# A change to a kernel

A Trainium2 kernel in raw Bass for eight cores. Each change is traced through the code before it is run; then its result is given, and at the end why.

## The inputs

From the reference program:

~~~python
kernel_name = 'mk_recurrent_d1_jaxref_2048_569d60'
~~~

The reference program's inputs, by name, type and shape, before any split over the cores:

~~~text
L0_attn_x: float32 [4, 2048, 2048]
L0_attn_mask: float32 [2, 1, 2048, 2048]
L0_attn_freqs_cos: float32 [16, 32]
L0_attn_freqs_sin: float32 [16, 32]
L0_attn_w_cq: float32 [2048, 1536]
L0_attn_q_norm_w: float32 [1536]
L0_attn_w_dq_nope: float32 [1536, 2048]
L0_attn_w_dq_rope: float32 [1536, 1024]
L0_attn_w_ckv: float32 [2048, 512]
L0_attn_kv_norm_w: float32 [512]
L0_attn_w_dk_nope: float32 [512, 2048]
L0_attn_w_dv: float32 [512, 2048]
L0_attn_w_k_rope: float32 [2048, 64]
L0_attn_w_proj: float32 [2048, 2048]
L0_ffn_W1: float32 [8192, 2048]
L0_ffn_W2: float32 [2048, 8192]
~~~

## The kernel

This version passes the check below. Parts that the changes do not touch are left out, as marked.

~~~python
import numpy as np
import concourse.bass as bass
import concourse.mybir as mybir
from concourse.bass_utils import run_bass_kernel_spmd
F32 = mybir.dt.float32
BF16 = mybir.dt.bfloat16
AF = mybir.ActivationFunctionType
ALU = mybir.AluOpType
AX = mybir.AxisListType
B, S, D = 4, 2048, 2048
H, D_NOPE, D_ROPE, D_V = 16, 128, 64, 128
R_Q, R_KV = 1536, 512
D_FF = 8192
EPS = 1e-5
D_QK = D_NOPE + D_ROPE
V_SCALE = float(np.float32(1.0) / np.sqrt(np.float32(H * D_V)))
QMAX, QMIN = 32767.0, -32768.0
MAGIC = 12582912.0
NEG = -1.0e30
OWN = [[0, 3, 4, 7, 8, 11, 12, 15],
       [1, 2, 5, 6, 9, 10, 13, 14]]
def build_program():
    nc = bass.Bass("TRN2", target_bir_lowering=False)
    x_d = nc.dram_tensor("xall", [S, D], F32, kind="ExternalInput")
    cst_d = nc.dram_tensor("consts", [128, 676], F32, kind="ExternalInput")
    w_ckv_d = nc.dram_tensor("wckv", [128, 4 * 2048], F32, kind="ExternalInput")
    w_kr_d = nc.dram_tensor("wkr", [128, 16 * 128], F32, kind="ExternalInput")
    w_cq_d = nc.dram_tensor("wcq", [12, 128, 2048], F32, kind="ExternalInput")
    w_dq_d = nc.dram_tensor("wdq", [24, 128, 1536], F32, kind="ExternalInput")
    w_dk_d = nc.dram_tensor("wdk", [H, 128, 512], F32, kind="ExternalInput")
    w_dv_d = nc.dram_tensor("wdv", [H, 128, 512], F32, kind="ExternalInput")
    w_pr_d = nc.dram_tensor("wpr", [4, 16, 128, 512], F32, kind="ExternalInput")
    w1_d = nc.dram_tensor("w1", [64, 128, 2048], F32, kind="ExternalInput")
    w2_d = nc.dram_tensor("w2", [64, 128, 2048], F32, kind="ExternalInput")
    out_d = nc.dram_tensor("out", [8 * 128, D], F32, kind="ExternalOutput")
    nkv_d = nc.dram_tensor("nkvD", [2, 4, 128, S], BF16)
    kr_d = nc.dram_tensor("krD", [2, 128, S], BF16)
    q_d = nc.dram_tensor("qD", [2, H, 128, 1024], BF16)
    qr_d = nc.dram_tensor("qrD", [H, 128, 1024], BF16)
    g_d = nc.dram_tensor("gD", [8, 4, 128, 512], F32)
    o_d = nc.dram_tensor("oD", [2, H, 128, 1024], BF16)
    heap = nc.alloc_sbuf_tensor("heap", [128, 53120], F32)
    heapb = heap[:, :].bitcast(BF16)
    banks = [nc.alloc_psum_tensor("pb%d" % i, [128, 512], F32) for i in range(8)]
    def f(c0, n, p0=0, p1=128):
        return heap[p0:p1, c0:c0 + n]
    def b(c0, n, p0=0, p1=128):
        return heapb[p0:p1, c0:c0 + n]
    C_IN = 0
    ident, ones = f(0, 128), f(128, 128)
    gq, gkv = (lambda m: f(640 + m, 1)), (lambda m: f(652 + m, 1))
    cos_t, sin_t = f(656, 8), f(664, 8)
    eps_c, epsq_c, magic_c = f(672, 1), f(673, 1), f(674, 1)
    identb = b(2 * 680, 128)
    maskb = b(2 * 744, 384)
    r2_t, r2_tmp = f(936, 8), f(1136, 8)
    r2 = lambda p: f(936 + p, 1)
    st_bn = lambda u, c: f(944 + 40 * (u % 2) + 6 * c, 6)
    st_bn4 = lambda u: f(944 + 40 * (u % 2), 24)
    st_mv = lambda u, k, n=1: f(944 + 40 * (u % 2) + 24 + k, n)
    st_u = lambda u: f(944 + 40 * (u % 2) + 26, 1)
    st_mr = lambda u: f(944 + 40 * (u % 2) + 27, 1)
    mx_t = lambda u, c, n=1: f(1040 + 16 * (u % 2) + c, n)
    nm_t = lambda u: f(1040 + 16 * (u % 2) + 4, 1)
    den_t = lambda u, c, n=1: f(1040 + 16 * (u % 2) + 5 + c, n)
    rc_t = lambda u: f(1040 + 16 * (u % 2) + 9, 1)
    XN, Z = 1152, 17536
    def xn(lo, kc, c0, n):
        return b(2 * XN + 16384 * lo + 1024 * kc + c0, n)
    def xt(g, lo, kc, n=256):
        return b(2 * Z + 8192 * (g % 2) + 4096 * lo + 256 * kc, n)
    x_t = lambda u, c0=0, n=2048: f(Z + 8192 + 2048 * (u % 2) + c0, n)
    xn_t = lambda u, c0=0, n=2048: f(Z + 12288 + 2048 * (u % 2) + c0, n)
    ckv_w = lambda lo, mc, kc, n=128: b(2 * (Z + 16384) + 8192 * lo + 2048 * mc + 128 * kc, n)
    kr_w = lambda lo, kc, n=128: b(2 * (Z + 24576) + 2048 * lo + 128 * kc, n)
    nkvf = lambda g, c0=0, n=1024: f(Z + 26624 + 1024 * (g % 2) + c0, n)
    sq_t = lambda c0, n: f(Z + 28672 + c0, n)
    ssum_t, rk_t = f(Z + 29696, 256), f(Z + 29952, 256)
    nk_st = lambda lo: b(2 * (Z + 30208) + 1024 * lo, 1024)
    kr_st = lambda lo: b(2 * (Z + 31232) + 256 * lo, 256)
    wf_a = lambda k, n: f(Z + 31488 + 1024 * (k % 2), n)
    nq = lambda lo, mc, c0, n: b(2 * Z + 12288 * lo + 1024 * mc + c0, n)
    cq_w = lambda lo, mc, kc, n=128: b(2 * (Z + (33536, 12288)[mc % 2]) + 2048 * lo + 128 * kc, n)
    sqt = lambda n2: f(Z + 14336 + 512 * (n2 % 2), 512)
    sqacc = lambda hf: f(Z + 15360 + 512 * hf, 512)
    rqb = lambda hf: f(Z + 29696 + 512 * hf, 512)
    dq_w = lambda lo, t, kc, n=128: b(2 * (Z + 16384 + 1536 * (t % 3)) + 1536 * lo + 128 * kc, n)
    qf_t = lambda n3, p0=0, p1=128: f(Z + 20992 + 512 * (n3 % 2), 512, p0, p1)
    qn_st = lambda k, lo, c0, n: b(2 * (Z + 22016 + 1024 * k) + 1024 * lo + c0, n)
    qr_st = lambda k, c0, n, p0=0, p1=128: b(2 * (Z + 24064) + 1024 * k + c0, n, p0, p1)
    w1_t = lambda c, kc, n=128: b(2 * (Z + 25088) + 2048 * (c % 4) + 128 * kc, n)
    w2_t = lambda q, kc, n=512: b(2 * (Z + 12288) + 2048 * (q % 4) + 512 * kc, n)
    acc_t = lambda tt, nt: f(Z + 2048 * tt + (0 if tt < 6 else 4096) + 512 * nt, 512)
    a_t = lambda c, lo, c0, n: b(2 * (Z + (20480, 29184)[(c // 4) % 2] + 1024 * (c % 4)) + 1024 * lo + c0, n)
    rb_t = lambda i: f(Z + 33280 + 512 * (i % 4), 512)
# ... lines 96 to 109 left out
    PW = [17408 + 512 * i for i in range(6)] + [33280 + 512 * i for i in range(4)] + \
        [25088 + 512 * i for i in range(8)] + [20480 + 512 * i for i in range(8)]
    pr_w = lambda n, lo, c0=0, w=512: b(2 * (Z + PW[n % 26]) + 512 * lo + c0, w)
    o_t = lambda h, lo, c0, n: b(2 * (XN + 1024 * h if h < 8 else Z + 1024 * h) + 1024 * lo + c0, n)
    gt = lambda o: f(XN + 8192 + 512 * (o % 4), 512)
    xr = lambda o: f(XN + 10240 + 512 * (o % 4), 512)
    y_t = lambda o: f(XN + 13312 + 512 * (o % 4), 512)
    def sem(name):
        return nc.alloc_semaphore(name="s_" + name)
    def sems(names):
        return [sem(n) for n in names.split()]
    cst_ld, cb_done, r2_done = sems("cst_ld cb_done r2_done")
    wf_ld = sems("wf_ld0 wf_ld1")
    wh_ld = sems("wh_ld0 wh_ld1 wh_ld2 wh_ld3")
    wsub = sem("wsub")
    x_ld = sems("x_ld0 x_ld1")
    bn_d, agg_d, sq_d, rec_d, mr_d, xn_d, tp, thi, tlo = sems("bn agg sqrt rec mr xn tp thi tlo")
    c_mm, c_cp, c_sq, ssa, ssb, ss_mm, rkq, rkr, nkn, nk_hi, nk_lo, kr_hi, kr_lo = \
        sems("c_mm c_cp c_sq ssa ssb ss_mm rkq rkr nkn nk_hi nk_lo kr_hi kr_lo")
    nk_out, kr_out = sems("nk_out kr_out")
    q_mm, q_hi, q_sq, q_lo, q_ac, rq_mm, rqq, rqr = sems("q_mm q_hi q_sq q_lo q_ac rq_mm rqq rqr")
    d_mm, qf_cp, d_hi, d_lo = sems("d_mm qf_cp d_hi d_lo")
    qn_out = sems("qn_out0 qn_out1")
    qr_out = sem("qr_out")
    w1_ld, w2_ld = sems("w1_ld0 w1_ld1 w1_ld2 w1_ld3"), sems("w2_ld0 w2_ld1 w2_ld2 w2_ld3")
    f1_mm, t_d, r1_d, r2_d, ge_d, a_hi, a_lo, f2_mm, acc_d, si_d, g_out = \
        sems("f1_mm t_d r1_d r2_d ge_d a_hi a_lo f2_mm acc_d si_d g_out")
    nkv_ld = sem("nkv_ld")
    q_ld = sems("q_ld0 q_ld1")
    kv_mm, kv_hi, kv_lo = sems("kv_mm kv_hi kv_lo")
    s_mm, mx_d, nm_d, e_d, den_d, rc_d, p_hi, p_lo = sems("s_mm mx_d nm_d e_d den_d rc_d p_hi p_lo")
    tr = [sems("trA0 trA1"), sems("trB0 trB1")]
    pv_mm, o_hi, o_lo = sems("pv_mm o_hi o_lo")
    o_out = sems("o_out0 o_out1")
    o_ld = [sem("o_ld%d" % h) for h in range(H)]
    pr_kc, p_mm, ym_d, yx_d = sems("pr_kc p_mm ym_d yx_d")
    gx_ld, y_out = sems("gx_ld0 gx_ld1 gx_ld2 gx_ld3"), sems("y_out0 y_out1 y_out2 y_out3")
    WJ = []
    for mc in range(4):
        for hf in range(2):
            c0 = 2048 * mc + 1024 * hf
            WJ.append((w_ckv_d[:, c0:c0 + 1024], wf_a(len(WJ), 1024),
                       ckv_w(0, mc, 8 * hf, 1024), ckv_w(1, mc, 8 * hf, 1024)))
    for hf in range(2):
        WJ.append((w_kr_d[:, 1024 * hf:1024 * (hf + 1)], wf_a(len(WJ), 1024),
                   kr_w(0, 8 * hf, 1024), kr_w(1, 8 * hf, 1024)))
    J_CQ = len(WJ)
    for mc in range(12):
        for hf in range(2):
            WJ.append((w_cq_d[mc][:, 1024 * hf:1024 * (hf + 1)], wf_a(len(WJ), 1024),
                       cq_w(0, mc, 8 * hf, 1024), cq_w(1, mc, 8 * hf, 1024)))
    J_DQ = len(WJ)
    for t in range(24):
        for hf in range(2):
            WJ.append((w_dq_d[t][:, 768 * hf:768 * (hf + 1)], wf_a(len(WJ), 768),
                       dq_w(0, t, 6 * hf, 768), dq_w(1, t, 6 * hf, 768)))
    J_KV = len(WJ)
    for h in range(H):
        WJ.append((w_dk_d[h], wf_b(len(WJ)), dk_w(h, 0, 0, 512), dk_w(h, 1, 0, 512)))
        WJ.append((w_dv_d[h], wf_b(len(WJ)), dv_w(h, 0, 0, 512), dv_w(h, 1, 0, 512)))
    J_PR = len(WJ)
    for n in range(64):
        WJ.append((w_pr_d[n // 16, n % 16], wf_b(len(WJ)), pr_w(n, 0), pr_w(n, 1)))
    def wload(e, k):
        if k >= 2:
            e.wait_ge(wsub, k - 1)
        e.dma_start(out=WJ[k][1], in_=WJ[k][0]).then_inc(wf_ld[k % 2], 16)
    def wcast(e, k):
        e.dma_start(out=WJ[k][2], in_=WJ[k][0]).then_inc(wh_ld[k % 4], 16)
    def wlow(e, k):
        e.wait_ge(wf_ld[k % 2], 16 * (k // 2 + 1))
        e.wait_ge(wh_ld[k % 4], 16 * (k // 4 + 1))
        e.tensor_tensor(WJ[k][3], WJ[k][1], WJ[k][2], ALU.subtract).then_inc(wsub, 1)
    CH, CHUNKS, CH_PREV = [], [], []
    bank_user = {}
    for h in range(H):
        for i in range(8):
            w = 128 * (i + 1)
            if i < 4:
                parts = [(4 + i % 2, w, 0, 0), (6 + i % 2, w, 1024, w)]
            else:
                parts = [(4, 512, 0, 0), (5, w - 512, 512, 512),
                         (6, 512, 1024, w), (7, w - 512, 1536, w + 512)]
            CH.append(len(CHUNKS))
            for part in parts:
                CH_PREV.append(bank_user.get(part[0], -1))
                bank_user[part[0]] = len(CHUNKS)
                CHUNKS.append(part)
    CH.append(len(CHUNKS))
    def kv_items(h, i):
        if i < 2:
            return [(False, h, 2 * i + j, 4 + 8 * h + 2 * i + j) for j in range(2)]
        if i >= 4 and h + 1 < H:
            return [(True, h + 1, i - 4, 4 + 8 * h + i)]
        return []
    K0 = [(True, 0, j, j) for j in range(4)]
    def pv_steps(h, i):
        if i in (2, 3) and h:
            return [(h - 1, 1, i - 2)]
        if i == 6:
            return [(h, 0, 0), (h, 0, 1)]
        return []
    def pv_end(h, g):
        return 2 * h + g + 1
    def piece_done(e, n):
        if n % 16 < 15:
            e.wait_ge(pr_kc, 15 * (n // 16) + n % 16 + 1)
        else:
            e.wait_ge(p_mm, 8 * (n // 16 + 1))
    def c_bank_free(e, n):
        g, m = n // 5, n % 5
        if m < 4:
            e.wait_ge(c_cp, 4 * g + m + 1)
        else:
            e.wait_ge(kr_lo, g + 1)
    def sync_prog(e):
        e.dma_start(out=f(C_IN, 676), in_=cst_d[:, :]).then_inc(cst_ld, 16)
        def x_load(u):
            if u >= 2:
                e.wait_ge(xn_d, u - 1)
            e.dma_start(out=x_t(u), in_=x_d[128 * u:128 * (u + 1), :]).then_inc(x_ld[u % 2], 16)
        x_load(0)
        wload(e, 0)
        wload(e, 1)
        x_load(1)
        for u in range(2, 16):
            if u < 7:
                wload(e, 2 * u - 2)
                wload(e, 2 * u - 1)
            x_load(u)
        for k in range(J_CQ + 2, J_KV):
            wload(e, k)
        e.wait_ge(f1_mm, 128)
        e.wait_ge(nk_out, 32 * 8)
        e.wait_ge(kr_out, 32 * 8)
        for lo in range(2):
            for kc in range(4):
                e.dma_start(out=nkv(lo, kc, 0, 2048), in_=nkv_d[lo, kc]).then_inc(nkv_ld, 16)
        for lo in range(2):
            e.dma_start(out=krr(lo, 0, 2048), in_=kr_d[lo]).then_inc(nkv_ld, 16)
        def q_load(h):
            if h >= 2:
                e.wait_ge(s_mm, CH[8 * (h - 1)])
            ld = q_ld[h % 2]
            for lo in range(2):
                e.dma_start(out=q_t(h, lo, 0, 1024), in_=q_d[lo, h]).then_inc(ld, 16)
            e.dma_start(out=qr_t(h, 0, 1024), in_=qr_d[h]).then_inc(ld, 16)
# ... lines 257 to 259 left out
        for k in range(J_KV, J_KV + 2):
            wload(e, k)
        q_load(0)
        q_load(1)
# ... lines 264 to 266 left out
        for k in range(J_KV + 2, J_KV + 4):
            wload(e, k)
        e.wait_ge(g_out, 16 * 32)
        for h in range(H):
            for i in range(8):
                u = 8 * h + i
                w = 128 * (i + 1)
                grp, q0 = i // 4, 128 * (i % 4)
                pt = ptb if grp else pta
                ld = tr[grp][i % 2]
                if h and i % 4 == 0:
# ... lines 278 to 292 left out
        for h in range(H):
# ... lines 294 to 297 left out
            if h == 15:
                for n in range(15, 18):
                    wload(e, J_PR + n)
            e.wait_ge(o_out[0], 32 * (h + 1))
            e.wait_ge(o_out[1], 32 * (h + 1))
            for lo in range(2):
                e.dma_start(out=o_t(h, lo, 0, 1024), in_=o_d[lo, h]).then_inc(o_ld[h], 16)
            if h < 15:
                wload(e, J_PR + h)
        e.wait_ge(s_mm, CH[-1])
        def gx_load(o):
            nt, tt = o // 8, o % 8
            if o >= 4:
                e.wait_ge(yx_d, o - 3)
            e.dma_start(out=gt(o), in_=g_d[tt, nt]).then_inc(gx_ld[o % 4], 16)
            e.dma_start(out=xr(o), in_=x_d[128 * tt:128 * (tt + 1), 512 * nt:512 * (nt + 1)]).then_inc(gx_ld[o % 4], 16)
        for n in range(18, 26):
            wload(e, J_PR + n)
        for o in range(4):
            gx_load(o)
        for nt in range(4):
            for n in range(26 + 16 * nt, min(64, 26 + 16 * (nt + 1))):
                wload(e, J_PR + n)
            for tt in range(8):
                o = 8 * nt + tt
                e.wait_ge(yx_d, o + 1)
                e.dma_start(out=out_d[128 * tt:128 * (tt + 1), 512 * nt:512 * (nt + 1)],
                            in_=y_t(o)).then_inc(y_out[o % 4], 16)
                if o + 4 < 32:
                    gx_load(o + 4)
        for j in range(4):
            e.wait_ge(y_out[j], 16 * 8)
    def gpsimd_prog(e):
        wcast(e, 0)
        wcast(e, 1)
        for k in range(2, J_CQ):
            wcast(e, k)
            wlow(e, k - 2)
        def a1_store(g):
            e.wait_ge(nk_hi, g + 1)
            e.dma_start(out=nkv_d[0][:, :, 256 * g:256 * (g + 1)].rearrange("m p t -> p m t"),
                        in_=nk_st(0).rearrange("p (m t) -> p m t", t=256)).then_inc(nk_out, 16)
            e.wait_ge(nk_lo, g + 1)
            e.dma_start(out=nkv_d[1][:, :, 256 * g:256 * (g + 1)].rearrange("m p t -> p m t"),
                        in_=nk_st(1).rearrange("p (m t) -> p m t", t=256)).then_inc(nk_out, 16)
            e.wait_ge(kr_lo, g + 1)
            for lo in range(2):
                e.dma_start(out=kr_d[lo][:, 256 * g:256 * (g + 1)], in_=kr_st(lo)).then_inc(kr_out, 16)
        wcast(e, J_CQ)
        wlow(e, J_CQ - 2)
        wcast(e, J_CQ + 1)
        wlow(e, J_CQ - 1)
        wlow(e, J_CQ)
        wlow(e, J_CQ + 1)
        for g in range(7):
            a1_store(g)
        e.wait_ge(tp, 60)
        wcast(e, J_CQ + 2)
        wcast(e, J_CQ + 3)
        wlow(e, J_CQ + 2)
        wlow(e, J_CQ + 3)
        a1_store(7)
        for mc in range(12):
            if mc + 2 < 12:
                e.wait_ge(q_mm, 2 * (mc + 1))
                for j in range(2):
                    wcast(e, J_CQ + 2 * (mc + 2) + j)
            elif mc == 10:
                for j in range(2):
                    wcast(e, J_DQ + j)
            for hf in range(2):
                n2 = 2 * mc + hf
                e.wait_ge(q_sq, n2 + 1)
                if mc == 0:
                    e.tensor_copy(sqacc(hf), sqt(n2)).then_inc(q_ac, 1)
                else:
                    e.wait_ge(q_ac, n2 - 1)
                    e.tensor_tensor(sqacc(hf), sqacc(hf), sqt(n2), ALU.add).then_inc(q_ac, 1)
            if mc + 2 < 12:
                for j in range(2):
                    wlow(e, J_CQ + 2 * (mc + 2) + j)
            elif mc == 10:
                wlow(e, J_DQ)
                wlow(e, J_DQ + 1)
        for t in range(1, 3):
            for j in range(2):
                wcast(e, J_DQ + 2 * t + j)
            for j in range(2):
                wlow(e, J_DQ + 2 * t + j)
        for t in range(24):
            p, k = t // 3, t % 3
            if t + 3 < 24:
                e.wait_ge(d_mm, 2 * (t + 1))
                for j in range(2):
                    wcast(e, J_DQ + 2 * (t + 3) + j)
                for j in range(2):
                    wlow(e, J_DQ + 2 * (t + 3) + j)
            else:
                if t == 21:
# ... lines 397 to 408 left out
        def low(c):
            for hf in range(2):
                i = 2 * c + hf
                e.wait_ge(a_hi, i + 1)
                e.tensor_tensor(a_t(c, 1, 512 * hf, 512), rb_t(i), a_t(c, 0, 512 * hf, 512),
                                ALU.subtract).then_inc(a_lo, 1)
        for c in range(64):
            low(c)
# ... lines 417 to 428 left out
        def o_store(h, g):
            i = 2 * h + g
            e.wait_ge(o_lo, i + 1)
            for lo in range(2):
                e.dma_start(out=o_d[lo, h][:, 512 * g:512 * (g + 1)], in_=o_st(i, lo)).then_inc(o_out[g], 16)
# ... lines 434 to 453 left out
        def piece(n):
            if n == 10:
                e.wait_ge(s_mm, CH[-1])
            if n == 18:
                e.wait_ge(pv_mm, 32)
            if n >= 26:
                piece_done(e, n - 26)
            wcast(e, J_PR + n)
        for n in range(18):
            piece(n)
            if n:
                wlow(e, J_PR + n - 1)
        o_store(15, 1)
        wlow(e, J_PR + 17)
        for n in range(18, 26):
            piece(n)
            wlow(e, J_PR + n)
        for nt in range(4):
            for n in range(26 + 16 * nt, min(64, 26 + 16 * (nt + 1))):
                piece(n)
                wlow(e, J_PR + n)
            for tt in range(8):
                o = 8 * nt + tt
                e.wait_ge(ym_d, o + 1)
                e.tensor_tensor(y_t(o), y_t(o), xr(o), ALU.add).then_inc(yx_d, 1)
    def w1_load(e, c):
        if c >= 4:
            e.wait_ge(f1_mm, 2 * (c - 3))
        elif c == 0:
            e.wait_ge(nk_lo, 8)
        e.dma_start(out=w1_t(c, 0, 2048), in_=w1_d[c]).then_inc(w1_ld[c % 4], 16)
    def w2_load(e, q):
        if q >= 4:
            e.wait_ge(f2_mm, 8 * (q - 3))
        e.dma_start(out=w2_t(q, 0, 2048), in_=w2_d[q]).then_inc(w2_ld[q % 4], 16)
    def tensor_prog(e):
        def mm3(o, wh, wl, xh, xl, first, last):
            e.matmul(o, wh, xh, start=first, stop=False)
            e.matmul(o, wh, xl, start=False, stop=False)
            return e.matmul(o, wl, xh, start=False, stop=last)
        def T(u):
            e.wait_ge(xn_d, u + 1)
            for c in range(4):
                qd = 4 * u + c
                if qd >= 3:
                    e.wait_ge(tlo, qd - 2)
                for q in range(4):
                    i = e.transpose(banks[qd % 3][:, 128 * q:128 * (q + 1)],
                                    xn_t(u, 512 * c + 128 * q, 128), ident)
                i.then_inc(tp, 1)
        def C(g, m):
            n = 5 * g + m
            if m == 0:
                e.wait_ge(tlo, 8 * (g + 1))
            if g == 0:
                e.wait_ge(wsub, 2 * (m + 1))
            if n >= 4:
                c_bank_free(e, n - 4)
            o = banks[4 + n % 4][:, 0:256]
            for kc in range(16):
                if g < 4:
                    xh, xl = xn(0, kc, 256 * g, 256), xn(1, kc, 256 * g, 256)
                else:
                    xh, xl = xt(g, 0, kc), xt(g, 1, kc)
                wh, wl = (ckv_w(0, m, kc), ckv_w(1, m, kc)) if m < 4 else (kr_w(0, kc), kr_w(1, kc))
                i = mm3(o, wh, wl, xh, xl, kc == 0, kc == 15)
            i.then_inc(c_mm, 1)
        def ss(g):
            e.wait_ge(ssb, g + 1)
            if g:
                e.wait_ge(rkq, g)
            e.matmul(banks[3][:, 0:256], ones, ssum_t, start=True, stop=True).then_inc(ss_mm, 1)
        e.wait_ge(cst_ld, 16)
        T(0)
        T(1)
        for g in range(8):
            C(g, 0)
            if g < 7:
                T(2 * g + 2)
            if g:
                ss(g - 1)
            C(g, 1)
            C(g, 2)
            if g < 7:
                T(2 * g + 3)
            C(g, 3)
            C(g, 4)
        for mc in range(12):
            e.wait_ge(wsub, J_CQ + 2 * (mc + 1))
            for hf in range(2):
                n2 = 2 * mc + hf
# ... lines 545 to 559 left out
        for t in range(24):
            if t == 1:
                e.wait_ge(q_ac, 24)
                for hf in range(2):
                    e.wait_ge(q_lo, 17 + hf)
                    e.matmul(banks[hf][:, 0:512], ones, sqacc(hf), start=True, stop=True).then_inc(rq_mm, 1)
            e.wait_ge(wsub, J_DQ + 2 * (t + 1))
            e.wait_ge(q_lo, 24)
            for hf in range(2):
# ... lines 569 to 577 left out
        def F1(c):
            e.wait_ge(w1_ld[c % 4], 16 * (c // 4 + 1))
            for hf in range(2):
                if c >= 2:
                    e.wait_ge(t_d, 2 * (c - 2) + hf + 1)
                else:
                    e.wait_ge(qf_cp, 48)
                o = banks[2 * (c % 2) + hf][:, 0:512]
                for kc in range(16):
                    e.matmul(o, w1_t(c, kc), xn(0, kc, 512 * hf, 512), start=(kc == 0), stop=False)
                    i = e.matmul(o, w1_t(c, kc), xn(1, kc, 512 * hf, 512), start=False, stop=(kc == 15))
                i.then_inc(f1_mm, 1)
# ... lines 590 to 608 left out
        def KV(item):
            is_k, h, j, n = item
            e.wait_ge(wsub, J_KV + 2 * h + (1 if is_k else 2))
            if n >= 3:
                e.wait_ge(kv_lo, n - 2)
# ... lines 614 to 671 left out
        e.wait_ge(acc_d, 512)
        e.wait_ge(cb_done, 2)
        for h in range(H):
            for i in range(8):
# ... lines 676 to 685 left out
        for nt in range(4):
            for kc in range(16):
                n = 16 * nt + kc
                e.wait_ge(wsub, J_PR + n + 1)
                if nt == 0:
                    e.wait_ge(o_ld[kc], 32)
                for tt in range(8):
                    if nt and kc == 0:
                        e.wait_ge(ym_d, 8 * (nt - 1) + tt + 1)
                    o = banks[tt][:, 0:512]
                    oh, ol = o_t(kc, 0, 128 * tt, 128), o_t(kc, 1, 128 * tt, 128)
                    e.matmul(o, oh, pr_w(n, 0), start=(kc == 0), stop=False)
                    e.matmul(o, ol, pr_w(n, 0), start=False, stop=False)
                    i = e.matmul(o, oh, pr_w(n, 1), start=False, stop=(kc == 15))
                    if kc == 15:
                        i.then_inc(p_mm, 1)
                if kc < 15:
                    i.then_inc(pr_kc, 1)
    def vector_prog(e):
        def stats(u):
            e.wait_ge(x_ld[u % 2], 16 * (u // 2 + 1))
            if u >= 2:
                e.wait_ge(xn_d, u - 1)
            for c in range(4):
                e.bn_stats(st_bn(u, c), x_t(u, 512 * c, 512)).then_inc(bn_d, 1)
            e.wait_ge(bn_d, 4 * (u + 1))
            e.bn_aggr(st_mv(u, 0, 2), st_bn4(u)).then_inc(agg_d, 1)
            e.wait_ge(sq_d, u + 1)
            e.reciprocal(st_u(u), st_u(u)).then_inc(rec_d, 1)
            e.wait_ge(rec_d, u + 1)
            e.tensor_scalar(st_mr(u), st_mv(u, 0), st_u(u), -1.0, ALU.mult, ALU.mult).then_inc(mr_d, 1)
        def t_dst(u, c, lo):
            if u < 8:
                v = b(2 * XN + 16384 * lo + 4096 * c, 4096).rearrange("p (k t) -> p k t", t=1024)
                return v[:, :, 128 * u:128 * (u + 1)]
            v = xt(u // 2, lo, 4 * c, 1024).rearrange("p (k t) -> p k t", t=256)
            return v[:, :, 128 * (u % 2):128 * (u % 2 + 1)]
        def t_low(u):
            for c in range(4):
                qd = 4 * u + c
                e.wait_ge(thi, qd + 1)
                e.tensor_tensor(t_dst(u, c, 1), banks[qd % 3][:, 0:512], t_dst(u, c, 0),
                                ALU.subtract).then_inc(tlo, 1)
        def sums(g):
            e.wait_ge(c_sq, g + 1)
            e.tensor_add(sq_t(0, 512), sq_t(0, 512), sq_t(512, 512)).then_inc(ssa, 1)
            e.wait_ge(ssa, g + 1)
            if g:
                e.wait_ge(ss_mm, g)
            e.tensor_add(ssum_t, sq_t(0, 256), sq_t(256, 256)).then_inc(ssb, 1)
        def norm(g):
            e.wait_ge(rkq, g + 1)
            e.reciprocal(rk_t, rk_t).then_inc(rkr, 1)
            e.wait_ge(rkr, g + 1)
            for mc in range(4):
                t = nkvf(g, 256 * mc, 256)
                e.scalar_tensor_tensor(t, t, gkv(mc), rk_t, ALU.mult, ALU.mult).then_inc(nkn, 1)
            e.wait_ge(nk_hi, g + 1)
            if g:
                e.wait_ge(nk_out, 32 * g)
            e.tensor_tensor(nk_st(1), nkvf(g), nk_st(0), ALU.subtract).then_inc(nk_lo, 1)
        def kr_low(g):
            e.wait_ge(kr_hi, g + 1)
            if g:
                e.wait_ge(kr_out, 32 * g)
            e.tensor_tensor(kr_st(1), banks[4 + (5 * g + 4) % 4][:, 0:256], kr_st(0),
                            ALU.subtract).then_inc(kr_lo, 1)
        e.wait_ge(cst_ld, 16)
        e.tensor_copy(identb, ident).then_inc(cb_done, 1)
        e.tensor_copy(maskb, f(256, 384)).then_inc(cb_done, 1)
        e.tensor_mul(r2_t, cos_t, cos_t).then_inc(r2_done, 1)
        e.tensor_mul(r2_tmp, sin_t, sin_t).then_inc(r2_done, 1)
        e.wait_ge(r2_done, 2)
        e.tensor_add(r2_t, r2_t, r2_tmp).then_inc(r2_done, 1)
        stats(0)
        stats(1)
        t_low(0)
        stats(2)
        t_low(1)
        for g in range(8):
            if g < 7:
                stats(2 * g + 3)
                t_low(2 * g + 2)
            if g:
                norm(g - 1)
            if g < 7:
                if 2 * g + 4 < 16:
                    stats(2 * g + 4)
                t_low(2 * g + 3)
            sums(g)
            kr_low(g)
        for n2 in range(24):
            mc, hf = n2 // 2, n2 % 2
            if n2 == 2:
                norm(7)
            e.wait_ge(q_sq, n2 + 1)
            e.scalar_tensor_tensor(nq(1, mc, 512 * hf, 512), banks[n2 % 8][:, 0:512], gq(mc),
                                   nq(0, mc, 512 * hf, 512), ALU.mult, ALU.subtract).then_inc(q_lo, 1)
        for hf in range(2):
            e.wait_ge(rqq, hf + 1)
            e.reciprocal(rqb(hf), rqb(hf)).then_inc(rqr, 1)
        e.wait_ge(r2_done, 3)
        for t in range(24):
            p, k = t // 3, t % 3
            for hf in range(2):
# ... lines 791 to 797 left out
                if k < 2:
                    e.tensor_mul(qf_t(n3), o, rqb(hf)).then_inc(qf_cp, 1)
                else:
                    e.scalar_tensor_tensor(qf_t(n3), o, r2(p), rqb(hf), ALU.mult, ALU.mult).then_inc(qf_cp, 1)
            for hf in range(2):
                n3 = 2 * t + hf
                e.wait_ge(d_hi, n3 + 1)
                if k < 2:
                    e.tensor_tensor(qn_st(k, 1, 512 * hf, 512), qf_t(n3), qn_st(k, 0, 512 * hf, 512),
                                    ALU.subtract).then_inc(d_lo, 1)
                else:
                    e.tensor_tensor(qr_st(0, 512 * hf, 512, 64, 128), qf_t(n3, 0, 64),
                                    qr_st(0, 512 * hf, 512, 0, 64), ALU.subtract)
                    e.tensor_tensor(qr_st(1, 512 * hf, 512, 0, 64), qf_t(n3, 64, 128),
                                    qr_st(1, 512 * hf, 512, 64, 128), ALU.subtract).then_inc(d_lo, 1)
        def rnd(c):
            for hf in range(2):
                i = 2 * c + hf
                e.wait_ge(t_d, i + 1)
                e.tensor_scalar(rb_t(i), rb_t(i), MAGIC, QMIN, ALU.subtract, ALU.max).then_inc(r1_d, 1)
                e.wait_ge(r1_d, i + 1)
                e.tensor_scalar_min(rb_t(i), rb_t(i), QMAX).then_inc(r2_d, 1)
        def high(c):
            s = c // 4
            if c == 0:
                for par in range(2):
                    e.wait_ge(qn_out[par], 32 * 8)
                e.wait_ge(qr_out, 32 * 8)
            if c % 4 == 0 and s >= 2:
                e.wait_ge(f2_mm, 32 * (s - 1))
            for hf in range(2):
                i = 2 * c + hf
                e.wait_ge(ge_d, i + 1)
                e.tensor_copy(a_t(c, 0, 512 * hf, 512), rb_t(i)).then_inc(a_hi, 1)
        def add(q):
            s, nt = q // 4, q % 4
            for tt in range(8):
                o8 = 8 * q + tt
                e.wait_ge(f2_mm, o8 + 1)
                if s == 0:
                    e.tensor_copy(acc_t(tt, nt), banks[4 + tt % 4][:, 0:512]).then_inc(acc_d, 1)
                else:
                    e.wait_ge(acc_d, o8 - 31)
                    e.tensor_add(acc_t(tt, nt), acc_t(tt, nt), banks[4 + tt % 4][:, 0:512]).then_inc(acc_d, 1)
# ... lines 842 to 849 left out
        def kv_low(item):
            is_k, h, j, n = item
            e.wait_ge(kv_hi, n + 1)
            o = banks[1 + n % 3][:, 0:512]
            if is_k:
                e.tensor_tensor(k_t(h, 1, 512 * j, 512), o, k_t(h, 0, 512 * j, 512), ALU.subtract).then_inc(kv_lo, 1)
            else:
                e.scalar_tensor_tensor(v_t(h, 1, 4 * j, 512), o, V_SCALE, v_t(h, 0, 4 * j, 512),
                                       ALU.mult, ALU.subtract).then_inc(kv_lo, 1)
        def row_max(u):
            n = CH[u + 1] - CH[u]
            if u >= 2:
                e.wait_ge(nm_d, u - 1)
            for ch in range(CH[u], CH[u + 1]):
                bank, w, k0, c0 = CHUNKS[ch]
                e.wait_ge(s_mm, ch + 1)
                e.reduce_max(mx_t(u, ch - CH[u]), banks[bank][:, 0:w], axis=AX.X).then_inc(mx_d, 1)
            e.wait_ge(mx_d, CH[u + 1])
            if u >= 2:
                e.wait_ge(e_d, CH[u - 1])
            e.tensor_reduce(nm_t(u), mx_t(u, 0, n), axis=AX.X, op=ALU.max, negate=True).then_inc(nm_d, 1)
        def denom(u):
            n = CH[u + 1] - CH[u]
            e.wait_ge(e_d, CH[u + 1])
            if u >= 2:
                e.wait_ge(p_lo, u - 1)
            e.reduce_sum(rc_t(u), den_t(u, 0, n), axis=AX.X).then_inc(den_d, 1)
            e.wait_ge(den_d, u + 1)
            e.reciprocal(rc_t(u), rc_t(u)).then_inc(rc_d, 1)
        def p_low(u):
            n = 256 * (u % 8 + 1)
            e.wait_ge(p_hi, u + 1)
            e.scalar_tensor_tensor(ph_t(u, 1, 0, n), p_t(u, 0, n), rc_t(u), ph_t(u, 0, 0, n),
                                   ALU.mult, ALU.subtract).then_inc(p_lo, 1)
        def o_low(h, g):
            i = 2 * h + g
            e.wait_ge(o_hi, i + 1)
            e.tensor_tensor(o_st(i, 1), banks[0][:, 0:512], o_st(i, 0), ALU.subtract).then_inc(o_lo, 1)
        for item in K0:
            kv_low(item)
# ... lines 890 to 907 left out
    def scalar_prog(e):
        def t_dst(u, c):
            if u < 8:
                v = b(2 * XN + 4096 * c, 4096).rearrange("p (k t) -> p k t", t=1024)
                return v[:, :, 128 * u:128 * (u + 1)]
            v = xt(u // 2, 0, 4 * c, 1024).rearrange("p (k t) -> p k t", t=256)
            return v[:, :, 128 * (u % 2):128 * (u % 2 + 1)]
        def norm_x(u):
            e.wait_ge(agg_d, u + 1)
            e.activation(st_u(u), st_mv(u, 1), AF.Sqrt, bias=eps_c, scale=1.0).then_inc(sq_d, 1)
            e.wait_ge(mr_d, u + 1)
            if u >= 2:
                e.wait_ge(tp, 4 * (u - 1))
            e.activation(xn_t(u), x_t(u), AF.Identity, bias=st_mr(u), scale=st_u(u)).then_inc(xn_d, 1)
        def t_high(u):
            g = u // 2
            if g >= 6:
                e.wait_ge(c_mm, 5 * (g - 1))
            for c in range(4):
                qd = 4 * u + c
                e.wait_ge(tp, qd + 1)
                e.activation(t_dst(u, c), banks[qd % 3][:, 0:512], AF.Copy).then_inc(thi, 1)
        def c_copy(g, m):
            n = 5 * g + m
            e.wait_ge(c_mm, n + 1)
            if m == 0 and g >= 2:
                e.wait_ge(nk_lo, g - 1)
            e.activation(nkvf(g, 256 * m, 256), banks[4 + n % 4][:, 0:256], AF.Copy).then_inc(c_cp, 1)
        def squares(g):
            e.wait_ge(c_cp, 4 * (g + 1))
            if g:
                e.wait_ge(ssb, g)
            e.activation(sq_t(0, 1024), nkvf(g), AF.Square).then_inc(c_sq, 1)
        def kr_high(g):
            n = 5 * g + 4
            e.wait_ge(c_mm, n + 1)
            if g:
                e.wait_ge(kr_out, 32 * g)
            e.activation(kr_st(0), banks[4 + n % 4][:, 0:256], AF.Copy).then_inc(kr_hi, 1)
        def norm_k(g):
            e.wait_ge(ss_mm, g + 1)
            if g:
                e.wait_ge(nkn, 4 * g)
            e.activation(rk_t, banks[3][:, 0:256], AF.Sqrt, bias=eps_c, scale=1.0 / R_KV).then_inc(rkq, 1)
            e.wait_ge(nkn, 4 * (g + 1))
            if g:
                e.wait_ge(nk_out, 32 * g)
                e.wait_ge(nk_lo, g)
            e.activation(nk_st(0), nkvf(g), AF.Copy).then_inc(nk_hi, 1)
        e.wait_ge(cst_ld, 16)
        norm_x(0)
        norm_x(1)
        t_high(0)
        norm_x(2)
        t_high(1)
        for g in range(8):
            if g < 7:
                norm_x(2 * g + 3)
                t_high(2 * g + 2)
            if g:
                norm_k(g - 1)
            c_copy(g, 0)
            c_copy(g, 1)
            if 2 * g + 4 < 16:
                norm_x(2 * g + 4)
            c_copy(g, 2)
            if g < 7:
                t_high(2 * g + 3)
            c_copy(g, 3)
            squares(g)
            kr_high(g)
        for n2 in range(24):
            mc, hf = n2 // 2, n2 % 2
# ... lines 981 to 983 left out
            e.wait_ge(q_mm, n2 + 1)
            e.activation(nq(0, mc, 512 * hf, 512), o, AF.Copy, scale=gq(mc)).then_inc(q_hi, 1)
            if n2 >= 2:
                e.wait_ge(q_ac, n2 - 1)
            e.activation(sqt(n2), o, AF.Square).then_inc(q_sq, 1)
        for hf in range(2):
            e.wait_ge(rq_mm, hf + 1)
            e.activation(rqb(hf), banks[hf][:, 0:512], AF.Sqrt, bias=epsq_c, scale=float(D_QK) / R_Q).then_inc(rqq, 1)
        for t in range(24):
            p, k = t // 3, t % 3
            for hf in range(2):
                n3 = 2 * t + hf
                e.wait_ge(qf_cp, n3 + 1)
                if k < 2:
                    if p:
                        e.wait_ge(qn_out[k], 32 * p)
                    e.activation(qn_st(k, 0, 512 * hf, 512), qf_t(n3), AF.Copy).then_inc(d_hi, 1)
                else:
                    if p:
                        e.wait_ge(qr_out, 32 * p)
                    e.activation(qr_st(0, 512 * hf, 512, 0, 64), qf_t(n3, 0, 64), AF.Copy)
                    e.activation(qr_st(1, 512 * hf, 512, 64, 128), qf_t(n3, 64, 128), AF.Copy).then_inc(d_hi, 1)
        def shift(c):
            for hf in range(2):
                i = 2 * c + hf
                e.wait_ge(f1_mm, i + 1)
                if i >= 4:
                    e.wait_ge(a_lo, i - 3)
                elif i == 0:
                    e.wait_ge(wsub, J_KV)
                e.activation(rb_t(i), banks[2 * (c % 2) + hf][:, 0:512], AF.Identity,
                             bias=magic_c, scale=10.0).then_inc(t_d, 1)
        def gelu(c):
            for hf in range(2):
                i = 2 * c + hf
                e.wait_ge(r2_d, i + 1)
                e.activation(rb_t(i), rb_t(i), AF.Gelu_apprx_tanh, scale=0.1).then_inc(ge_d, 1)
        for c in range(64):
            shift(c)
# ... lines 1023 to 1027 left out
        def kv_high(item):
            is_k, h, j, n = item
            e.wait_ge(kv_mm, n + 1)
            o = banks[1 + n % 3][:, 0:512]
            if is_k:
                e.activation(k_t(h, 0, 512 * j, 512), o, AF.Copy).then_inc(kv_hi, 1)
            else:
                e.activation(v_t(h, 0, 4 * j, 512), o, AF.Copy, scale=V_SCALE).then_inc(kv_hi, 1)
        def exps(u):
            e.wait_ge(nm_d, u + 1)
            if u >= 2:
                e.wait_ge(p_lo, u - 1)
            for ch in range(CH[u], CH[u + 1]):
                bank, w, k0, c0 = CHUNKS[ch]
                e.activation(p_t(u, c0, w), banks[bank][:, 0:w], AF.Exp, bias=nm_t(u), scale=1.0,
                             accum_out=den_t(u, ch - CH[u])).then_inc(e_d, 1)
        def o_high(h, g):
            i = 2 * h + g
            e.wait_ge(pv_mm, i + 1)
            if h:
                e.wait_ge(o_out[g], 32 * h)
            e.activation(o_st(i, 0), banks[0][:, 0:512], AF.Copy).then_inc(o_hi, 1)
        for item in K0:
            kv_high(item)
# ... lines 1052 to 1062 left out
        def _(e):
            sync_prog(e)
        @block.gpsimd
        def _(e):
            gpsimd_prog(e)
        @block.tensor
        def _(e):
            tensor_prog(e)
        @block.vector
        def _(e):
            vector_prog(e)
        @block.scalar
        def _(e):
            scalar_prog(e)
# ... lines 1077 to 1082 left out
    def arr(a):
        return np.asarray(a, f32)
    def cc(a):
        return np.ascontiguousarray(a)
    def chunks(w, n, m):
        k = w.shape[0] // 128
        return cc(w.reshape(k, 128, n, m).transpose(2, 1, 0, 3).reshape(n, 128, k * m))
# ... lines 1090 to 1154 left out
~~~

## The check

Each version is built for the chip and then run in the instruction-level simulator with its race detector on. The run must end, and the outputs must be finite and agree with the reference within bounds. A version can fail by a data race, a semaphore race, a deadlock, NaN or inf, wrong values, a read of memory that it has not written, or a refusal by the build. The simulator fills memory that was never written with NaN and refuses most reads of bytes that still belong to an earlier tile.

## Change 1, to the kernel above

~~~diff
--- before.py
+++ after.py
@@ -79,6 +79,7 @@
     nk_st = lambda lo: b(2 * (Z + 30208) + 1024 * lo, 1024)
     kr_st = lambda lo: b(2 * (Z + 31232) + 256 * lo, 256)
     wf_a = lambda k, n: f(Z + 31488 + 1024 * (k % 2), n)
+    wf_0 = lambda k: f(Z + 1024 * k if k < 8 else Z + 31488 + 1024 * (k % 2), 1024)
     nq = lambda lo, mc, c0, n: b(2 * Z + 12288 * lo + 1024 * mc + c0, n)
     cq_w = lambda lo, mc, kc, n=128: b(2 * (Z + (33536, 12288)[mc % 2]) + 2048 * lo + 128 * kc, n)
     sqt = lambda n2: f(Z + 14336 + 512 * (n2 % 2), 512)
@@ -121,7 +122,9 @@
     cst_ld, cb_done, r2_done = sems("cst_ld cb_done r2_done")
     wf_ld = sems("wf_ld0 wf_ld1")
     wh_ld = sems("wh_ld0 wh_ld1 wh_ld2 wh_ld3")
-    wsub = sem("wsub")
+    wsub, w0_hi, msk_ld = sems("wsub w0_hi msk_ld")
+    w0_ld = [sem("w0_ld%d" % k) for k in range(10)]
+    x0_ld = sems("x0_ld0 x0_ld1 x0_ld2 x0_ld3")
     x_ld = sems("x_ld0 x_ld1")
     bn_d, agg_d, sq_d, rec_d, mr_d, xn_d, tp, thi, tlo = sems("bn agg sqrt rec mr xn tp thi tlo")
     c_mm, c_cp, c_sq, ssa, ssb, ss_mm, rkq, rkr, nkn, nk_hi, nk_lo, kr_hi, kr_lo = \
@@ -148,10 +151,10 @@
     for mc in range(4):
         for hf in range(2):
             c0 = 2048 * mc + 1024 * hf
-            WJ.append((w_ckv_d[:, c0:c0 + 1024], wf_a(len(WJ), 1024),
+            WJ.append((w_ckv_d[:, c0:c0 + 1024], wf_0(len(WJ)),
                        ckv_w(0, mc, 8 * hf, 1024), ckv_w(1, mc, 8 * hf, 1024)))
     for hf in range(2):
-        WJ.append((w_kr_d[:, 1024 * hf:1024 * (hf + 1)], wf_a(len(WJ), 1024),
+        WJ.append((w_kr_d[:, 1024 * hf:1024 * (hf + 1)], wf_0(len(WJ)),
                    kr_w(0, 8 * hf, 1024), kr_w(1, 8 * hf, 1024)))
     J_CQ = len(WJ)
     for mc in range(12):
@@ -171,14 +174,24 @@
     for n in range(64):
         WJ.append((w_pr_d[n // 16, n % 16], wf_b(len(WJ)), pr_w(n, 0), pr_w(n, 1)))
     def wload(e, k):
-        if k >= 2:
+        if k >= J_CQ:
             e.wait_ge(wsub, k - 1)
-        e.dma_start(out=WJ[k][1], in_=WJ[k][0]).then_inc(wf_ld[k % 2], 16)
+        if k < J_CQ:
+            e.dma_start(out=WJ[k][1], in_=WJ[k][0]).then_inc(w0_ld[k], 16)
+        else:
+            e.dma_start(out=WJ[k][1], in_=WJ[k][0]).then_inc(wf_ld[k % 2], 16)
     def wcast(e, k):
         e.dma_start(out=WJ[k][2], in_=WJ[k][0]).then_inc(wh_ld[k % 4], 16)
+    def whigh(e, k):
+        e.wait_ge(w0_ld[k], 16)
+        e.activation(WJ[k][2], WJ[k][1], AF.Copy).then_inc(w0_hi, 1)
     def wlow(e, k):
-        e.wait_ge(wf_ld[k % 2], 16 * (k // 2 + 1))
-        e.wait_ge(wh_ld[k % 4], 16 * (k // 4 + 1))
+        if k < J_CQ:
+            e.wait_ge(w0_hi, k + 1)
+            e.tensor_tensor(WJ[k][3], WJ[k][1], WJ[k][2], ALU.subtract).then_inc(wsub, 1)
+            return
+        e.wait_ge(wf_ld[k % 2], 16 * ((k - J_CQ) // 2 + 1))
+        e.wait_ge(wh_ld[k % 4], 16 * ((k - (J_CQ + (k - J_CQ) % 4)) // 4 + 1))
         e.tensor_tensor(WJ[k][3], WJ[k][1], WJ[k][2], ALU.subtract).then_inc(wsub, 1)
     CH, CHUNKS, CH_PREV = [], [], []
     bank_user = {}
@@ -223,19 +236,28 @@
         else:
             e.wait_ge(kr_lo, g + 1)
     def sync_prog(e):
-        e.dma_start(out=f(C_IN, 676), in_=cst_d[:, :]).then_inc(cst_ld, 16)
+        for c in range(4):
+            e.dma_start(out=x_t(0, 512 * c, 512), in_=x_d[0:128, 512 * c:512 * (c + 1)]).then_inc(x0_ld[c], 16)
+        e.dma_start(out=f(C_IN, 256), in_=cst_d[:, 0:256]).then_inc(cst_ld, 16)
+        e.dma_start(out=f(C_IN + 640, 36), in_=cst_d[:, 640:676]).then_inc(cst_ld, 16)
         def x_load(u):
             if u >= 2:
-                e.wait_ge(xn_d, u - 1)
+                e.wait_ge(xn_d, 4 * (u - 1))
             e.dma_start(out=x_t(u), in_=x_d[128 * u:128 * (u + 1), :]).then_inc(x_ld[u % 2], 16)
-        x_load(0)
-        wload(e, 0)
-        wload(e, 1)
         x_load(1)
-        for u in range(2, 16):
-            if u < 7:
-                wload(e, 2 * u - 2)
-                wload(e, 2 * u - 1)
+        for k in range(4):
+            wload(e, k)
+        x_load(2)
+        for k in range(4, 8):
+            wload(e, k)
+        x_load(3)
+        for k in range(8, 10):
+            wload(e, k)
+        e.dma_start(out=f(C_IN + 256, 384), in_=cst_d[:, 256:640]).then_inc(msk_ld, 16)
+        for u in range(4, 16):
+            if u == 8:
+                wload(e, J_CQ)
+                wload(e, J_CQ + 1)
             x_load(u)
         for k in range(J_CQ + 2, J_KV):
             wload(e, k)
@@ -328,11 +350,8 @@
         for j in range(4):
             e.wait_ge(y_out[j], 16 * 8)
     def gpsimd_prog(e):
-        wcast(e, 0)
-        wcast(e, 1)
-        for k in range(2, J_CQ):
-            wcast(e, k)
-            wlow(e, k - 2)
+        for k in range(J_CQ):
+            wlow(e, k)
         def a1_store(g):
             e.wait_ge(nk_hi, g + 1)
             e.dma_start(out=nkv_d[0][:, :, 256 * g:256 * (g + 1)].rearrange("m p t -> p m t"),
@@ -343,14 +362,14 @@
             e.wait_ge(kr_lo, g + 1)
             for lo in range(2):
                 e.dma_start(out=kr_d[lo][:, 256 * g:256 * (g + 1)], in_=kr_st(lo)).then_inc(kr_out, 16)
-        wcast(e, J_CQ)
-        wlow(e, J_CQ - 2)
-        wcast(e, J_CQ + 1)
-        wlow(e, J_CQ - 1)
-        wlow(e, J_CQ)
-        wlow(e, J_CQ + 1)
         for g in range(7):
             a1_store(g)
+            if g == 0:
+                wcast(e, J_CQ)
+                wcast(e, J_CQ + 1)
+            if g == 1:
+                wlow(e, J_CQ)
+                wlow(e, J_CQ + 1)
         e.wait_ge(tp, 60)
         wcast(e, J_CQ + 2)
         wcast(e, J_CQ + 3)
@@ -492,9 +511,9 @@
             e.matmul(o, wh, xl, start=False, stop=False)
             return e.matmul(o, wl, xh, start=False, stop=last)
         def T(u):
-            e.wait_ge(xn_d, u + 1)
             for c in range(4):
                 qd = 4 * u + c
+                e.wait_ge(xn_d, qd + 1)
                 if qd >= 3:
                     e.wait_ge(tlo, qd - 2)
                 for q in range(4):
@@ -523,10 +542,17 @@
             if g:
                 e.wait_ge(rkq, g)
             e.matmul(banks[3][:, 0:256], ones, ssum_t, start=True, stop=True).then_inc(ss_mm, 1)
-        e.wait_ge(cst_ld, 16)
+        e.wait_ge(cst_ld, 32)
         T(0)
         T(1)
-        for g in range(8):
+        C(0, 0)
+        C(0, 1)
+        T(2)
+        C(0, 2)
+        C(0, 3)
+        T(3)
+        C(0, 4)
+        for g in range(1, 8):
             C(g, 0)
             if g < 7:
                 T(2 * g + 2)
@@ -703,10 +729,13 @@
                     i.then_inc(pr_kc, 1)
     def vector_prog(e):
         def stats(u):
-            e.wait_ge(x_ld[u % 2], 16 * (u // 2 + 1))
+            if u:
+                e.wait_ge(x_ld[u % 2], 16 * ((u + 1) // 2))
             if u >= 2:
-                e.wait_ge(xn_d, u - 1)
+                e.wait_ge(xn_d, 4 * (u - 1))
             for c in range(4):
+                if u == 0:
+                    e.wait_ge(x0_ld[c], 16)
                 e.bn_stats(st_bn(u, c), x_t(u, 512 * c, 512)).then_inc(bn_d, 1)
             e.wait_ge(bn_d, 4 * (u + 1))
             e.bn_aggr(st_mv(u, 0, 2), st_bn4(u)).then_inc(agg_d, 1)
@@ -750,18 +779,11 @@
                 e.wait_ge(kr_out, 32 * g)
             e.tensor_tensor(kr_st(1), banks[4 + (5 * g + 4) % 4][:, 0:256], kr_st(0),
                             ALU.subtract).then_inc(kr_lo, 1)
-        e.wait_ge(cst_ld, 16)
-        e.tensor_copy(identb, ident).then_inc(cb_done, 1)
-        e.tensor_copy(maskb, f(256, 384)).then_inc(cb_done, 1)
-        e.tensor_mul(r2_t, cos_t, cos_t).then_inc(r2_done, 1)
-        e.tensor_mul(r2_tmp, sin_t, sin_t).then_inc(r2_done, 1)
-        e.wait_ge(r2_done, 2)
-        e.tensor_add(r2_t, r2_t, r2_tmp).then_inc(r2_done, 1)
         stats(0)
         stats(1)
         t_low(0)
+        t_low(1)
         stats(2)
-        t_low(1)
         for g in range(8):
             if g < 7:
                 stats(2 * g + 3)
@@ -774,6 +796,14 @@
                 t_low(2 * g + 3)
             sums(g)
             kr_low(g)
+        e.wait_ge(cst_ld, 32)
+        e.wait_ge(msk_ld, 16)
+        e.tensor_copy(identb, ident).then_inc(cb_done, 1)
+        e.tensor_copy(maskb, f(256, 384)).then_inc(cb_done, 1)
+        e.tensor_mul(r2_t, cos_t, cos_t).then_inc(r2_done, 1)
+        e.tensor_mul(r2_tmp, sin_t, sin_t).then_inc(r2_done, 1)
+        e.wait_ge(r2_done, 2)
+        e.tensor_add(r2_t, r2_t, r2_tmp).then_inc(r2_done, 1)
         for n2 in range(24):
             mc, hf = n2 // 2, n2 % 2
             if n2 == 2:
@@ -918,9 +948,13 @@
             e.wait_ge(mr_d, u + 1)
             if u >= 2:
                 e.wait_ge(tp, 4 * (u - 1))
-            e.activation(xn_t(u), x_t(u), AF.Identity, bias=st_mr(u), scale=st_u(u)).then_inc(xn_d, 1)
+            for c in range(4):
+                e.activation(xn_t(u, 512 * c, 512), x_t(u, 512 * c, 512), AF.Identity,
+                             bias=st_mr(u), scale=st_u(u)).then_inc(xn_d, 1)
         def t_high(u):
             g = u // 2
+            if g == 4:
+                e.wait_ge(wsub, J_CQ)
             if g >= 6:
                 e.wait_ge(c_mm, 5 * (g - 1))
             for c in range(4):
@@ -954,13 +988,33 @@
                 e.wait_ge(nk_out, 32 * g)
                 e.wait_ge(nk_lo, g)
             e.activation(nk_st(0), nkvf(g), AF.Copy).then_inc(nk_hi, 1)
-        e.wait_ge(cst_ld, 16)
+        e.wait_ge(cst_ld, 32)
         norm_x(0)
         norm_x(1)
         t_high(0)
+        whigh(e, 0)
+        whigh(e, 1)
+        t_high(1)
+        whigh(e, 2)
+        whigh(e, 3)
         norm_x(2)
-        t_high(1)
-        for g in range(8):
+        c_copy(0, 0)
+        whigh(e, 4)
+        whigh(e, 5)
+        t_high(2)
+        c_copy(0, 1)
+        whigh(e, 6)
+        whigh(e, 7)
+        norm_x(3)
+        c_copy(0, 2)
+        whigh(e, 8)
+        whigh(e, 9)
+        t_high(3)
+        c_copy(0, 3)
+        squares(0)
+        norm_x(4)
+        kr_high(0)
+        for g in range(1, 8):
             if g < 7:
                 norm_x(2 * g + 3)
                 t_high(2 * g + 2)
~~~

### Trace

1. Hunks in order.
 - `wf_0` places staging pieces k<8 at Z..Z+8192 and pieces 8 and 9 at Z+31488 and Z+32512.
 - New semaphores `w0_hi`, `msk_ld`, `w0_ld[10]`, `x0_ld[4]`.
 - WJ entries 0..9 use `wf_0`.
 - `wload`, `wlow` and the new `whigh`: the first ten pieces are cast by ScalarE from fp32 instead of by a DMA cast; later pieces count from J_CQ=10.
 - sync: x tile 0 in four column pieces, constants in three DMAs, new load order.
 - gpsimd: ten `wlow` first; pieces 10 and 11 move into the a1_store loop.
 - tensor: `T` waits on xn_d per 512 columns; the g=0 body is unrolled as C0 C1 T2 C2 C3 T3 C4.
 - vector: `stats` waits rescaled; `t_low(1)` placed before `stats(2)`; constant preparation moved after the g loop.
 - scalar: norm_x in four pieces; t_high waits wsub at g=4; the g=0 body is unrolled with whigh interleaved.

2. Staging space. Pieces 0..7 lie at Z..Z+8192, which is also `xt`, first written at u=8. Could t_high(8) overwrite a piece not yet subtracted? `if g == 4: e.wait_ge(wsub, J_CQ)` requires all ten wlow. t_high(10) follows it on ScalarE, and VectorE writes the low half only after thi. x_t begins at Z+8192, so it does not touch the pieces. Closed.

3. Slots 8 and 9 against pieces 10 and 11. wf_a(10)=Z+31488 is the slot of piece 8. `wload(10)` waits wsub>=9, so wlow(8) has finished; wload(11) waits 10. Ordered.

4. wlow counts. k=10: wf_ld[0]>=16, wh_ld[2]>=16. k=12: (12-(10+2))//4+1=1, so wh_ld[0]>=16. k=14: wf_ld[0]>=48, after loads 10, 12 and 14; wh_ld[2]>=32, after casts 10 and 14. Pieces below 10 no longer increment either family, so the counts match.

5. xn_d scaling. norm_x now gives 4 per tile. x_load(u) waits 4*(u-1), which is all of norm_x(u-2), the last reader of that x slot. T(u) column c waits 4u+c+1. stats: u=1 wants x_ld[1]>=16, u=2 wants x_ld[0]>=16 (its first increment, since x_load(0) is gone), u=3 wants x_ld[1]>=32. All agree with the loads issued. Tile 0 is gated by x0_ld[c] one piece at a time.

6. Constants. cst_ld receives 16 twice and the printed waits want 32, so both DMAs must land. VectorE now runs `norm` without its own wait; its read of gkv follows `rkq`, which ScalarE produces after `e.wait_ge(cst_ld, 32)`. The mask columns are read after msk_ld. Nothing is open here.

7. The unrolled first group needs a walk over the queues.
 - VectorE: stats(0), stats(1), t_low(0), t_low(1), stats(2); then, in the loop at g=0, stats(3), t_low(2), stats(4), t_low(3), sums(0), kr_low(0).
 - ScalarE: norm_x(0), norm_x(1), t_high(0), whigh 0 and 1, t_high(1), whigh 2 and 3, norm_x(2), c_copy(0,0), whigh 4 and 5, t_high(2), c_copy(0,1), whigh 6 and 7, norm_x(3), and so on.
 - TensorE: T(0), T(1), C(0,0), C(0,1), T(2), C(0,2), C(0,3), T(3), C(0,4).

8. Opening trips. stats(0) and stats(1) need sq_d 1 and 2, from norm_x(0) and norm_x(1), both at the head of ScalarE. T(0) with qd=3 needs tlo>=1, from t_low(0), which needs thi 1. t_high(0) is running by then, so it moves. T(1), qd 4..7, needs tlo 2..5, all from t_low(0) and the first step of t_low(1); t_high(1) feeds them column by column. tlo reaches 8.

9. Next, stats(2) meets norm_x(2). x_load(2) waits xn_d>=4, already met. whigh 0..3 have their loads issued before it. norm_x(2) gives sq_d=3 and, after mr_d=3, xn_d=12. C(0,0) needs tlo>=8 and wsub>=2; C(0,1) needs wsub>=4, from whigh 0..3 and the gpsimd subtractions. c_copy(0,0) proceeds. Pieces 4 and 5 are loaded after x_load(2) without any wait, so whigh 4 and 5 proceed. No stop so far.

10. Now ScalarE stands in t_high(2). Can all four of its columns finish? They wait tp>=9, 10, 11, 12. T(2) on TensorE handles qd=8..11 under `e.wait_ge(tlo, qd - 2)`, that is tlo>=6, 7, 8, 9. The first three are satisfied by the 8 increments of t_low(0) and t_low(1). qd=11 wants tlo=9, and the ninth increment is the first subtraction of t_low(2).

11. Where is VectorE? t_low(2) stands behind stats(3), as the loop keeps `stats(2 * g + 3)` before `t_low(2 * g + 2)`. stats(3) gets its data: x_load(3) waits xn_d>=8, which holds. After bn_aggr it reaches `e.wait_ge(sq_d, u + 1)`, sq_d>=4. The only producer of the fourth sq_d is the Sqrt at the start of norm_x(3).

12. norm_x(3) is on ScalarE after t_high(2), c_copy(0,1) and whigh 6 and 7. The Trainium skill's PSUM page says ScalarE and VectorE queues are strict FIFO, so neither instruction can be passed. The ring is: t_high(2) column 3 waits tp=12; T(2) qd=11 waits tlo=9; t_low(2) waits for stats(3) to leave the queue; stats(3) waits sq_d=4; norm_x(3) waits behind t_high(2).

13. Could anything else lift one of these? tp is incremented only in T, tlo only in t_low, sq_d only in norm_x. Values freeze at tp=11, tlo=8, sq_d=3. Before the change, norm_x(3) was issued ahead of t_high(2) (`norm_x(2 * g + 3)` then `t_high(2 * g + 2)`), which made sq_d=4 available; the new first group reverses that pair while VectorE keeps its order. No timing breaks the ring.

14. Remaining places, briefly. Groups g>=1 on ScalarE keep norm_x before t_high. ScalarE's Copy from fp32 to bf16 in SBUF and GpSimd's subtract on SBUF are legal uses of those engines. Parts of sync_prog and gpsimd_prog are left out, but they come after the first group and cannot feed tp, tlo or sq_d from their engines as printed.

15. Weighing: no unordered access was found before the stall, and the ring is certain on every schedule, within the first group. The forecast is a deadlock with ScalarE in t_high(2), TensorE at the fourth column group of T(2) and VectorE in stats(3).

Verdict before the run: it deadlocks (chance of passing: 2 in 100).

### Result

The version deadlocked.

~~~text
DeadlockException: Deadlock detected!
simulate(): machine quiescent with 5 timeline(s) still parked — deadlock:
  Core 0: ACT waits for PE, PE waits for DVE, DVE waits for ACT.
  Core 0: ACT is stuck at I-33377 (EventSemaphore, just before kernel.py:963): s_tp (Sem134) is 11 and must be >= 12. PE I-3792 (Matmult, kernel.py:520) would add 1, but comes 4 instructions after I-3788, where PE is stuck; 52 more instructions would add to it.
  Core 0: PE is stuck at I-3788 (EventSemaphore, just before kernel.py:520): s_tlo (Sem136) is 8 and must be >= 9. DVE I-27700 (TensorTensor, kernel.py:756) would add 1, but comes 5 instructions after I-27695, where DVE is stuck; 55 more instructions would add to it.
  Core 0: DVE is stuck at I-27695 (EventSemaphore, just before kernel.py:743): s_sqrt (Sem130) is 3 and must be >= 4. ACT I-33386 (Activation, kernel.py:947) would add 1, but comes 9 instructions after I-33377, where ACT is stuck; 12 more instructions would add to it.
  Core 0: PL is stuck at I-1610 (EventSemaphore, just before kernel.py:191): s_w0_hi (Sem110) is 6 and must be >= 7. ACT I-33382 (Activation, kernel.py:187) would add 1, but comes 5 instructions after I-33377, where ACT is stuck; 3 more instructions would add to it.
  Core 0: SP is stuck at I-70 (EventSemaphore, just before kernel.py:246): s_xn (Sem133) is 12 and must be >= 16. ACT I-33389 (Activation, kernel.py:952) would add 1, but comes 12 instructions after I-33377, where ACT is stuck; 51 more instructions would add to it.
~~~

## Trying a fix

Steps 10 to 13 found this ring: s_tp 11 of 12, s_tlo 8 of 9, s_sqrt 3 of 4. The same slip waits unreported at tile 3: t_high(3) precedes norm_x(4), while VectorE runs stats(4) before t_low(3). ScalarE must issue both norms before those copies.

~~~diff
--- before.py
+++ after.py
@@ -1002,16 +1002,16 @@
         whigh(e, 4)
         whigh(e, 5)
+        norm_x(3)
         t_high(2)
         c_copy(0, 1)
         whigh(e, 6)
         whigh(e, 7)
-        norm_x(3)
         c_copy(0, 2)
         whigh(e, 8)
         whigh(e, 9)
+        norm_x(4)
         t_high(3)
         c_copy(0, 3)
         squares(0)
-        norm_x(4)
         kr_high(0)
         for g in range(1, 8):
~~~

norm_x(3) needs tp 8 and a tile loaded after xn_d 8; norm_x(4) needs tp 12 and a tile loaded after xn_d 12. All come from earlier work, so stats(3) and stats(4) release t_low(2) and t_low(3). C(0,3) still gets its weights before T(3). No count changes. The remaining risk is a fault of the change that the stall hid, in piece counts past 10 or in left-out lines. Chance of passing: 86 in 100.

The patched version passed the check.

The run confirms that the whole check passes with both norms moved; neither move was tested alone, and the patched version was not run on a chip. It cures the fault and keeps the unrolled group with its interleaved `whigh`. It gives up `t_high(2)`, `c_copy(0, 1)` and pieces 6 and 7 going ahead of `norm_x(3)`, and `t_high(3)`, `c_copy(0, 3)` and `squares(0)` going ahead of `norm_x(4)`. By the printed waits, another place to mend is VectorE's g=0 trip, with `t_low(2)` put before `stats(3)` and `t_low(3)` before `stats(4)`.

## Why change 1 failed

The deciding rule comes from the code's waits plus the Trainium skill's PSUM page: ScalarE and VectorE queues are strict FIFO, so a wait at the head of a queue holds every increment queued behind it.

Before the change, ScalarE issued `norm_x(2 * g + 3)` before `t_high(2 * g + 2)` and `norm_x(2 * g + 4)` before `t_high(2 * g + 3)`. Both pairs matched VectorE's `stats` before `t_low`, and that match protected the first group.

A chip would hang too (not run).

The trace in hindsight. Step 12 decided it, fed by steps 10 and 11; step 13 freezes the three counts at the values that the message gives. Step 14 cleared groups g>=1 and passed over the second reversed pair inside the first group, t_high(3) before norm_x(4) against stats(4) before t_low(3); that is an omission. There qd=15 needs tlo 13, the first increment of t_low(3). The patched version keeps the staging slots, the rescaled xn_d waits and the moved constants, so steps 2 to 6 stand under the simulator's check. The ring does not rest on the left-out lines that step 14 sets after the first group.

To carry over. When the calls of one engine are reordered, as in an unrolled loop body, lay its call order beside that of each engine it exchanges semaphores with, and check each swapped pair, here norm_x against t_high and stats against t_low, for a ring using the real counts at that point.
